# A change to a kernel

A Trainium2 kernel in raw Bass. Each change is traced through the code before it is run; then its result is given, and at the end why.

## The inputs

From the reference program:

~~~python
kernel_name = 'mk_gnn_preln_d2_gnn_r8_0da2e2'
~~~

The reference program's inputs, by name, type and shape:

~~~text
x: float32 [12500, 32]
src: int32 [200000]
dst: int32 [200000]
edge_attr_3: float32 [200000, 3]
L0_gnn_stn1_w: float32 [125, 1, 64]
L0_gnn_stn1_b: float32 [64]
L0_gnn_stn2_w: float32 [125, 64, 64]
L0_gnn_stn2_b: float32 [64]
L0_gnn_stn3_w: float32 [64, 64]
L0_gnn_stn3_b: float32 [64]
L0_gnn_stn4_w: float32 [64, 3]
L0_gnn_stn4_b: float32 [3]
L0_gnn_conv_w: float32 [125, 32, 32]
L0_gnn_conv_b: float32 [32]
L1_gnn_W_gat: float32 [32, 128]
L1_gnn_attn_l: float32 [4, 32]
L1_gnn_attn_r: float32 [4, 32]
L1_gnn_W_ih: float32 [96, 128]
L1_gnn_W_hh: float32 [96, 32]
L1_gnn_b_ih: float32 [96]
L1_gnn_b_hh: float32 [96]
~~~

## The kernel

This version passes the check below. Parts that the changes do not touch are left out, as marked.

~~~python
from contextlib import ExitStack
import concourse.bass as bass
from concourse import mybir
F32 = mybir.dt.float32
BF16 = mybir.dt.bfloat16
I32 = mybir.dt.int32
U32 = mybir.dt.uint32
ALU = mybir.AluOpType
ACT = mybir.ActivationFunctionType
X = mybir.AxisListType.X
P = 128
N = 12500
E = 200000
NB = -(-N // P)
NP = NB * P
NT = 1568
EP = P * NT
LAST = E - (P - 1) * NT
G = 8
NG = NT // G
WN = 4
NW = P // WN
NQ = NW // G
SPREADS = 4
ROW = 8
EPS = 1e-5
FEAT = 32
HID = 64
K = 125
HEADS = 4
BIG = 1e30
BT = 18
BANKS = 4
KEEP = 20
BROWS = BT * P
PARTS = (slice(0, 112), slice(112, P - 1))
TAIL = BROWS
SLOPE = 0.2
KNOTS = (1.0, -3.0, 2.0, -2.0)
PIECE = 112
PIECES = NT // PIECE
GW = FEAT + HEADS
RUN = 40
BLANK = 14
AT_RING = 4
AT_SLOT = 8
AT_TURNS = NT // (AT_RING * AT_SLOT)
AT_TURN_BITS = (AT_RING * AT_SLOT * P).bit_length() - 1
RING = 4
SET = 7
GW2 = NW // 2
SLOT_OF = (4, 4)
RWORDS = HID + KEEP
def bc(ap, shape):
    return ap.to_broadcast(shape)
class Chain:
    def __init__(self, eng, sem):
        self.eng, self.sem, self.n = eng, sem, 0
    def __call__(self, ins):
        self.n += 1
        ins.then_inc(self.sem, 1)
        self.eng.wait_ge(self.sem, self.n)
def allocators(nc, ctx):
    def sb(name, shape, dt=F32):
        return ctx.enter_context(nc.sbuf_tensor(name, shape, dt))
    def ps(name, shape, dt=F32):
        return ctx.enter_context(nc.psum_tensor(name, shape, dt))
    def sem(name):
        return ctx.enter_context(nc.semaphore(name))
    return sb, ps, sem
# ... lines 71 to 74 left out
        def _(pool):
            pool.iota(c.ramp_i[:, :], pattern=[[1, P]], base=0, channel_multiplier=0).then_inc(ready, 1)
            pool.iota(c.part_i[:, :], pattern=[[0, 1]], base=0, channel_multiplier=1).then_inc(ready, 1)
# ... lines 78 to 106 left out
    shape = [P, NB, FEAT]
# ... lines 108 to 119 left out
def node_view(dram, f):
    return dram.rearrange("(b p) f -> p b f", p=P)
# ... lines 122 to 154 left out
        def _(act):
            act.wait_ge(var_ready, 1)
            act.activation(stat[:, 2, :], stat[:, 1, :], ACT.Sqrt).then_inc(std_ready, 1)
# ... lines 158 to 183 left out
def count_and_prefix(nc, c, d, sem):
# ... lines 185 to 189 left out
    with nc.Block() as block, ExitStack() as ctx:
        sb, ps, _ = allocators(nc, ctx)
        lo_hot, hi_hot = sb("cnt_lo", [P, 2, G, P], BF16), sb("cnt_hi", [P, 2, G, NB], BF16)
        last_lo, last_hi = sb("cnt_last_lo", [P, PIECES, P], BF16), sb("cnt_last_hi", [P, PIECES, NB], BF16)
        piece, piece_at = sb("cnt_piece", [P, NB, PIECE], I32), sb("cnt_piece_at", [P, NB], U32)
# ... lines 195 to 215 left out
        def _(dve):
# ... lines 217 to 225 left out
            def prefix(k, cnt):
                chain(dve.tensor_copy(tot_sb[:, k, :], total[:, k * P:k * P + NB]))
                chain(dve.tensor_tensor_scan(c.scan[:, :], bc(c.ones[:, 0:1], [P, NB]), tot_sb[:, k, :], 0.0,
                                             ALU.mult, ALU.add))
                chain(dve.tensor_tensor(c.scan[:, :], c.scan[:, :], tot_sb[:, k, :], ALU.subtract))
                chain(dve.tensor_tensor(c.base[:, k, :], c.scan[:, :], within[:, k * P:k * P + NB], ALU.add))
# ... lines 232 to 237 left out
            with dve.Fori(0, NG // 2) as i:
                for u in range(2):
                    dve.wait_ge(free, i * 2 + u + 1)
                    at = bass.ds((i * 2 + u) * G, G)
                    dve.tensor_tensor(lo_hot[:, u, :, :], bc(c.ramp_bf[:, :].unsqueeze(1), [P, G, P]),
                                      bc(c.src_lo[:, at].unsqueeze(2), [P, G, P]), ALU.is_equal).then_inc(made, 1)
                    dve.tensor_tensor(hi_hot[:, u, :, :], bc(c.ramp_bf[:, 0:NB].unsqueeze(1), [P, G, NB]),
                                      bc(c.src_hi[:, at].unsqueeze(2), [P, G, NB]), ALU.is_equal).then_inc(made, 1)
            dve.wait_ge(counted, 3)
            chain(dve.tensor_copy(c.deg[:, :], count[0][:, 0:NB]))
            dve.sem_inc(pe_ready, 1)
            dve.wait_ge(fetched, NB * 16)
            for k in range(0, NB, SET):
                at = slice(k, k + SET)
                chain(dve.tensor_tensor(below[:, :, :], piece[:, at, :], bc(node_i[:, at].unsqueeze(2), [P, SET, PIECE]),
                                        ALU.is_lt))
                chain(dve.tensor_reduce(lower[:, at], below[:, :, :], X, ALU.add))
            chain(dve.scalar_tensor_tensor(start[:, 0:NB], c.base[:, 1, :], float(PIECE), lower[:, :], ALU.mult, ALU.add))
            chain(dve.memset(start[:, NB:NB + 1], float(EP)))
# ... lines 257 to 310 left out
            chain(dve.tensor_reduce(fullest[:, 1:2], over[:, :], X, ALU.add))
            chain(dve.tensor_copy(c.block_passes[:, 0:1], fullest[:, 1:2]))
            dve.wait_ge(act_c, 1)
            last = N // WN
            chain(dve.tensor_tensor(fill[:, 0:last], starts[:, 1:last + 1], starts[:, 0:last], ALU.subtract))
            chain(dve.tensor_reduce(fullest[:, 0:1], fill[:, 0:last], X, ALU.max))
            chain(dve.tensor_scalar(fullest[:, 1:2], fullest[:, 0:1], float(P - 1), float(P), ALU.add, ALU.max))
            chain(dve.tensor_copy(full_i[:, :], fullest[:, 1:2]))
            chain(dve.tensor_scalar(c.pass_count[:, 0:1], full_i[:, :], 7, None, ALU.logical_shift_right))
        @block.gpsimd
        def _(pool):
            pool.wait_ge(placed, 1)
            for b in range(NB):
                pool.indirect_dma_start(
                    out=piece[:, b, :], out_offset=None, in_=d.dst_key,
                    in_offset=bass.IndirectOffsetOnAxis(ap=piece_at[:, b:b + 1], axis=0)).then_inc(fetched, 16)
        @block.tensor
        def _(pe):
            pe.wait_ge(last_made, 2)
            for j in range(PIECES):
                last = pe.matmul(count[1][:, 0:NB], last_lo[:, j, :], last_hi[:, j, :], start=(j == 0),
                                 stop=(j == PIECES - 1))
            last.then_inc(counted, 1)
            pe.matmul(count[0][:, 0:NB], c.zeros[:, 0:P], c.zeros[:, 0:NB], start=True, stop=False).then_inc(free, 2)
            pe.wait_ge(pe_ready, 1)
            def sums(k, cnt):
                pe.matmul(total[:, k * P:k * P + NB], c.ones[:, :], cnt, start=True, stop=True)
                pe.matmul(within[:, k * P:k * P + NB], c.after[:, :], cnt, start=True, stop=True).then_inc(counted, 1)
            sums(1, c.base[:, 1, :])
            with pe.Fori(0, NG // 2) as i:
                for u in range(2):
                    pe.wait_ge(made, i * 4 + u * 2 + 2)
                    for j in range(G):
                        last = pe.matmul(count[0][:, 0:NB], lo_hot[:, u, j, :], hi_hot[:, u, j, :],
                                         start=False, stop=False, skip_group_check=True)
                    last.then_inc(free, 1)
            pe.matmul(count[0][:, 0:NB], c.zeros[:, 0:P], c.zeros[:, 0:NB], start=False, stop=True).then_inc(counted, 1)
            pe.wait_ge(pe_ready, 2)
            sums(0, c.deg[:, :])
            pe.wait_ge(pe_ready, 3)
            pe.transpose(turned[0:NB, 0:P], c.base[:, 0, :], c.ident[:, :])
            pe.matmul(after_ps[:, 0:NB], follow[:, :], start[:, 0:NB], start=True, stop=False)
            pe.matmul(after_ps[:, 0:NB], corner[:, :], start[:, 1:NB + 1], start=False, stop=True).then_inc(counted, 1)
            pe.wait_ge(pe_ready, 4)
            pe.transpose(turned[0:1, 2 * P:3 * P], most[:, :], c.ident[:, :]).then_inc(counted, 1)
        @block.sync
        def _(sp):
            sp.wait_ge(off_made, 1)
            sp.dma_start(d.off[0].rearrange("(b w) -> b w", w=NW), off[:, :]).then_inc(stored, 16)
            sp.wait_ge(stored, 16)
            sp.dma_start(starts[0:1, :], d.off[0].rearrange("(a w) -> a w", a=1)).then_inc(stored, 16)
            sp.wait_ge(stored, 32)
            sp.sem_inc(act_c, 1)
def sort_edges(nc, c, d, sem):
    hots_made = sem("rk_hots_made")
    turned = sem("rk_turned")
    lo_ready = sem("rk_lo_ready")
    cols_made = sem("rk_cols_made")
    rows_made = sem("rk_rows_made")
    looked = sem("rk_looked")
    updated = sem("rk_updated")
    table_ready = sem("rk_table_ready")
    sums = sem("rk_sums")
    place_made = sem("rk_place_made")
    rec_ready = sem("rk_rec_ready")
    scattered = c.scattered
    pool_turn = sem("rk_pool_turn")
    tail_made = sem("rk_tail_made")
    earlier_made = sem("rk_earlier_made")
    blank_made, blank_stored = sem("rk_blank_made"), sem("rk_blank_stored")
    with nc.Block() as block, ExitStack() as ctx:
        sb, ps, _ = allocators(nc, ctx)
        lo_hot, hi_hot = sb("rk_lo", [P, 2, G, P], BF16), sb("rk_hi", [P, 2, G, NB], BF16)
        lo_t = sb("rk_lo_t", [P, 2, G, P])
        table = sb("rk_table", [P, 2, NB])
        junk, junk_l = sb("rk_junk", [P, 2, G // 2, 3, P], BF16), sb("rk_junk_l", [P, 2, G, NB], BF16)
        earlier = sb("rk_earlier", [P, 2, P])
        in_tile, before = sb("rk_in_tile", [P, 2, G]), sb("rk_before", [P, 2, G])
        place = sb("rk_place", [P, 2, G], U32)
        rec = sb("rk_rec", [P, 2, G, ROW])
        cols = sb("rk_cols", [P, 2, G])
        tail = sb("rk_tail", [P, 2, TAIL // P // 2 * ROW])
        blank = sb("rk_blank", [P, BLANK, GW])
        lo_ps = ps("rk_lo_ps", [P, G, P], BF16)
        rows = ps("rk_rows_ps", [P, 2, G, P])
        look = ps("rk_look_ps", [P, 2, 512])
        run = ps("rk_run_ps", [P, 512])
        @block.vector
        def _(dve):
            def hots(g, u):
                at = bass.ds(g * G, G)
                dve.tensor_tensor(lo_hot[:, u, :, :], bc(c.ramp_bf[:, :].unsqueeze(1), [P, G, P]),
                                  bc(c.src_lo[:, at].unsqueeze(2), [P, G, P]), ALU.is_equal).then_inc(hots_made, 1)
                dve.tensor_tensor(hi_hot[:, u, :, :], bc(c.ramp_bf[:, 0:NB].unsqueeze(1), [P, G, NB]),
                                  bc(c.src_hi[:, at].unsqueeze(2), [P, G, NB]), ALU.is_equal).then_inc(hots_made, 1)
            dve.memset(tail[:, :, :], -1.0).then_inc(tail_made, 1)
            dve.memset(blank[:, :, :], 0.0).then_inc(blank_made, 1)
            dve.memset(earlier[:, 0, :], 1.0).then_inc(earlier_made, 1)
            dve.tensor_copy(earlier[:, 1, :], c.before[:, :]).then_inc(earlier_made, 1)
            dve.wait_ge(earlier_made, 2)
            dve.sem_inc(sums, 4)
            dve.sem_inc(place_made, 2)
            hots(0, 0)
            with dve.Fori(0, NG // 2) as i:
                for u in range(2):
                    g = i * 2 + u
                    dve.wait_ge(updated, g * (G // 2) + 1)
                    hots(g + 1, 1 - u)
                    dve.wait_ge(rows_made, g + 1)
                    dve.wait_ge(place_made, g + 1)
                    for j in range(G):
                        odd = j % 2
                        dve.scalar_tensor_tensor(
                            junk[:, u, j // 2, odd:2 * odd + 1, :], rows[:, u, j - odd:j + 1, :],
                            c.src[:, bass.ds(g * G + j, 1)], earlier[:, 1 - odd:2, :], ALU.is_equal, ALU.mult,
                            accum_out=in_tile[:, u, j:j + 1]).then_inc(sums, 1)
                        dve.wait_ge(looked, g * G + j + 1)
                        dve.tensor_tensor_reduce(junk_l[:, u, j, :], look[:, j % 2, 0:NB], hi_hot[:, u, j, :], 1.0, 0.0,
                                                 ALU.mult, ALU.add, before[:, u, j:j + 1]).then_inc(sums, 1)
                    dve.wait_ge(sums, (g + 1) * 2 * G + 4)
                    dve.wait_ge(scattered[u], i * (16 * G) + 16)
                    dve.tensor_tensor(place[:, u, :], in_tile[:, u, :], before[:, u, :], ALU.add)\
                        .then_inc(place_made, 1)
        @block.sync
        def _(sp):
            rows_v = d.rows4[0:EP, :].rearrange("(k p t) w -> k p (t w)", p=P, t=BLANK)
            sp.wait_ge(blank_made, 1)
            with sp.Fori(0, NT // BLANK) as k:
                sp.dma_start(rows_v[bass.ds(k, 1), :, :].rearrange("k p w -> (k p) w"),
                             blank[:, :, :].rearrange("p t w -> p (t w)")).then_inc(blank_stored, 16)
            sp.dma_start(d.rows4[EP:EP + P, :], blank[:, 0, :]).then_inc(blank_stored, 16)
            sp.dma_start(d.rows[EP:EP + P, :], blank[:, :, :].rearrange("p t w -> p (t w)")[:, 0:RWORDS])\
                .then_inc(blank_stored, 16)
            sp.wait_ge(blank_stored, (NT // BLANK + 2) * 16)
        @block.tensor
        def _(pe):
            def turn(g, u):
                pe.wait_ge(hots_made, g * 2 + 2)
                if not (isinstance(g, int) and g == 0):
                    pe.wait_ge(lo_ready, g * 4)
                for j in range(G):
                    last = pe.transpose(lo_ps[:, j, :], lo_hot[:, u, j, :], c.ident_bf[:, :])
                last.then_inc(turned, 1)
            def rows_of(g, u, k):
                if k == 0:
                    pe.wait_ge(cols_made, g + 1)
                for j in (2 * k, 2 * k + 1):
                    last = pe.matmul(rows[:, u, j, :], bc(cols[:, u, j:j + 1], [P, P]), c.ident[:, :],
                                     start=True, stop=True)
                if k == G // 2 - 1:
                    last.then_inc(rows_made, 1)
            pe.matmul(run[:, 0:NB], c.ident[:, :], c.base[:, 0, :], start=True, stop=True).then_inc(updated, 1)
            turn(0, 0)
            for k in range(G // 2):
                rows_of(0, 0, k)
            with pe.Fori(0, NG // 2) as i:
                for u in range(2):
                    g = i * 2 + u
                    for k in range(G // 2):
                        pe.wait_ge(lo_ready, g * 4 + k + 1)
                        pe.wait_ge(table_ready, g * (G // 2) + k + 1)
                        for j in (2 * k, 2 * k + 1):
                            last = pe.matmul(run[:, 0:NB], lo_hot[:, u, j, :], hi_hot[:, u, j, :],
                                             start=False, stop=True, skip_group_check=True)
                        last.then_inc(updated, 1)
                        for j in (2 * k, 2 * k + 1):
                            pe.wait_ge(sums, g * 2 * G + 2 * j + 2)
                            pe.matmul(look[:, j % 2, 0:NB], lo_t[:, u, j, :], table[:, k % 2, :],
                                      start=True, stop=True).then_inc(looked, 1)
                        if k == 1:
                            turn(g + 1, 1 - u)
                        rows_of(g + 1, 1 - u, k)
        @block.scalar
        def _(act):
            def take_cols(g, u):
                act.activation(cols[:, u, :], c.src[:, bass.ds(g * G, G)], ACT.Copy).then_inc(cols_made, 1)
            def take_lo(u, q):
                act.activation(lo_t[:, u, 2 * q:2 * q + 2, :], lo_ps[:, 2 * q:2 * q + 2, :], ACT.Copy)\
                    .then_inc(lo_ready, 1)
            take_cols(0, 0)
            act.wait_ge(updated, 1)
            act.activation(table[:, 0, :], run[:, 0:NB], ACT.Copy).then_inc(table_ready, 1)
            act.wait_ge(turned, 1)
            for q in range(4):
                take_lo(0, q)
            with act.Fori(0, NG // 2) as i:
                for u in range(2):
                    g = i * 2 + u
                    act.wait_ge(rows_made, g + 1)
                    take_cols(g + 1, 1 - u)
                    act.wait_ge(scattered[u], i * (16 * G) + 16)
                    act.activation(rec[:, u, :, :], c.rec[:, bass.ds(g * G, G), :], ACT.Copy).then_inc(rec_ready, 1)
                    for k in range(G // 2):
                        act.wait_ge(updated, g * (G // 2) + k + 2)
                        act.activation(table[:, (k + 1) % 2, :], run[:, 0:NB], ACT.Copy).then_inc(table_ready, 1)
                        if k == 2:
                            act.wait_ge(turned, g + 2)
                        if k >= 2:
                            take_lo(1 - u, 2 * k - 4)
                            take_lo(1 - u, 2 * k - 3)
        @block.gpsimd
        def _(pool):
            pool.wait_ge(tail_made, 1)
            for u in range(2):
                at = EP + u * (TAIL // 2)
                pool.dma_start(d.rec[at:at + TAIL // 2, :].rearrange("(p t) w -> p (t w)", p=P), tail[:, u, :])\
                    .then_inc(scattered[u], 16)
            with pool.Fori(0, NG // 2) as i:
                for u in range(2):
                    g = i * 2 + u
                    pool.wait_ge(place_made, g + 3)
                    pool.wait_ge(rec_ready, g + 1)
                    pool.sem_inc(pool_turn, 1)
                    for j in range(G):
                        pool.indirect_dma_start(
                            out=d.rec, out_offset=bass.IndirectOffsetOnAxis(ap=place[:, u, j:j + 1], axis=0),
                            in_=rec[:, u, j, :], in_offset=None).then_inc(scattered[u], 16)
            for u in range(2):
                pool.wait_ge(scattered[u], (NG // 2) * 16 * G + 16)
def block_loop(eng, passes, body, before=None, end=None):
    n = eng.value_load(passes, min_val=1, max_val=EP // BROWS + 1)
    with eng.Fori(0, n) as o:
        if before is not None:
            before(o)
        with eng.Fori(0, NB // 2) as h:
            for u in range(2):
                body(h * 2 + u, o * (NB // 2) + h, u)
        if end is not None:
            end(o)
class Offsets:
    def __init__(self, sb, sem, name, first, n, count):
        self.first, self.count = first, count
        self.now = sb(f"{name}_off_now", [1, n], I32)
        self.ready = sem(f"{name}_off_ready")
        self.taken = sem(f"{name}_off_taken")
    def load(self, sp):
        sp.dma_start(self.now[0:1, :], self.first).then_inc(self.ready, 16)
    def next_pass(self, sp, o):
        sp.wait_ge(self.ready, o + 16)
        sp.sem_inc(self.taken, 1)
    def step(self, dve, o):
        dve.wait_ge(self.ready, o + 16)
        dve.tensor_scalar(self.now[:, :], self.now[:, :], float(self.count), float(EP), ALU.add, ALU.min)\
            .then_inc(self.ready, 1)
        dve.wait_ge(self.ready, o + 17)
        dve.sem_inc(self.taken, 1)
def hat_sides(act, c, pos, hat, sides, bend, bent, count, ready):
    for j, knot, scale in ((0, 0, -4.0), (4, 1, 4.0)):
        act.activation(hat[:, :, :, j], pos, ACT.Relu, bias=c.knots[:, knot:knot + 1], scale=scale)
    for k, knot, scale in ((0, 2, -4.0), (1, 3, 4.0)):
        act.activation(sides[:, :, :, k], pos, ACT.Relu, bias=c.knots[:, knot:knot + 1], scale=scale)
    act.activation(bend, pos, ACT.Abs, bias=c.knots[:, 3:4], scale=4.0).then_inc(bent, 1)
    act.wait_ge(bent, count)
    act.activation(hat[:, :, :, 2], bend, ACT.Relu, bias=c.knots[:, 0:1], scale=-1.0).then_inc(ready, 1)
def conv_of_ones(nc, c, d, sem, conv_out):
    loaded = [sem(f"c1_loaded{u}") for u in range(2)]
    weight_loaded = sem("c1_weight")
    seq = sem("c1_seq")
    mark_made = sem("c1_mark_made")
    basis_made = sem("c1_basis_made")
    summed = sem("c1_summed")
    sums_taken = sem("c1_sums_taken")
    mixed = sem("c1_mixed")
    added = sem("c1_added")
    cleared = sem("c1_cleared")
    copied = sem("c1_copied")
    kept = sem("c1_kept")
    indexed = sem("c1_indexed")
# ... lines 579 to 582 left out
    with nc.Block() as block, ExitStack() as ctx:
# ... lines 584 to 591 left out
        mark = sb("c1_mark", [P, 2, BT, P])
        sums = sb("c1_sums", [K, 2, P])
        wsb = sb("c1_w", [K, HID])
        offsets = Offsets(sb, sem, "c1", c.block_start[0:1, 0, :], NB, BROWS)
# ... lines 596 to 598 left out
        def _(sp):
            offsets.load(sp)
            sp.dma_start(wsb[:, :], d.stn1_w.rearrange("k i o -> k (i o)")).then_inc(weight_loaded, 16)
            def next_pass(o):
                offsets.next_pass(sp, o)
            def body(b, pair, u):
                sp.wait_ge(summed, pair * 2 + u + 1)
                sp.wait_ge(copied, (pair * 2 + u) * 2 + 2)
                off = sp.value_load(offsets.now[0:1, bass.ds(b, 1)], min_val=0, max_val=EP)
                sp.dma_start(rin[:, u, :, :], d.rec[bass.ds(off, BROWS), :].rearrange("(p t) w -> p t w", t=BT))\
                    .then_inc(loaded[u], 16)
            block_loop(sp, c.block_passes[:, 0:1], body, before=next_pass)
# ... lines 611 to 619 left out
                def after_step(n):
                    dve.wait_ge(seq, item * steps + n)
                def make_mark(t):
                    w = slice(t, t + half)
                    dve.tensor_tensor(mark[:, u, w, :], bc(rel[:, w].unsqueeze(2), [P, half, P]),
                                      bc(c.ramp[:, :].unsqueeze(1), [P, half, P]), ALU.is_equal).then_inc(mark_made, 1)
                def make_basis(t):
                    w = slice(t, t + half)
                    dve.tensor_tensor(basis[:, u, w, :, :],
                                      bc(plane[:, u, w, :, :].rearrange("p t a b -> p t (a b)").unsqueeze(3),
                                         [P, half, 25, 5]),
                                      bc(hat[:, u, w, 2, :].unsqueeze(2), [P, half, 25, 5]), ALU.mult)\
                        .then_inc(basis_made, 1)
# ... lines 633 to 651 left out
            def next_pass(o):
                dve.wait_ge(kept, o * (NB * 16) + (NB * 16 + 32))
                offsets.step(dve, o)
            block_loop(dve, c.block_passes[:, 0:1], body, end=next_pass)
        @block.tensor
        def _(pe):
            pe.wait_ge(weight_loaded, 16)
            pe.matmul(back[0][0:1, 0:1], c.zeros[:, 0:1], c.zeros[:, 0:1], start=True, stop=True).then_inc(summed, 2)
            def mix(b, item, u):
                pe.wait_ge(added, item + 1)
                pe.matmul(back[u][:, 0:HID], c.ident[:, :],
                          conv_out[:, bass.ds(b, 1), :].rearrange("p b o -> p (b o)"), start=True, stop=False)
                pe.wait_ge(sums_taken, item + 3)
                pe.matmul(back[u][:, 0:HID], sums[:, u, :], wsb[:, :], start=False, stop=True).then_inc(mixed, 1)
            def body(b, pair, u):
                item = pair * 2 + u
# ... lines 668 to 680 left out
        def _(act):
# ... lines 682 to 687 left out
            def take(b, item, u):
                act.wait_ge(mixed, item + 1)
                act.activation(conv_out[:, bass.ds(b, 1), :].rearrange("p b o -> p (b o)"), back[u][:, 0:HID], ACT.Copy)\
                    .then_inc(added, 1)
            def prepare(b, pair, u):
                item = pair * 2 + u
                act.wait_ge(loaded[u], pair * 16 + 16)
                act.wait_ge(kept, item * 16 + 16)
                act.activation(keep[:, u, :, 0:1], rin[:, u, :, 0:1], ACT.Copy).then_inc(copied, 1)
                act.activation(keep[:, u, :, 1:4], rin[:, u, :, 2:5], ACT.Copy).then_inc(copied, 1)
                hat_sides(act, c, rin[:, u, :, 2:5], hat[:, u, :, :, :], sides[:, u, :, :, :], bend[:, u, :, :], bent,
                          item + 1, sides_made)
            def store(b, pair, u):
                item = pair * 2 + u
                act.wait_ge(copied, item * 2 + 6)
                act.wait_ge(hats_made, item * 2 + 2)
                act.wait_ge(kept, item * 16 + 32)
                act.sem_inc(act_turn, 1)
                off = act.value_load(offsets.now[0:1, bass.ds(b, 1)], min_val=0, max_val=EP)
                act.dma_start(d.rows[bass.ds(off, BROWS), HID:HID + KEEP].rearrange("(p t) w -> p t w", t=BT),
                              keep[:, u, :, :]).then_inc(kept, 16)
            def take_sums(item, u):
                act.wait_ge(summed, item + 3)
                act.activation(sums[:, u, :], acc[u][:, 0:P], ACT.Copy).then_inc(sums_taken, 1)
            n = act.value_load(c.block_passes[:, 0:1], min_val=1, max_val=EP // BROWS + 1)
            with act.Fori(0, n) as o:
# ... lines 714 to 730 left out
            act.wait_ge(indexed, 16)
def flow_conv(nc, c, d, sem, name, turn, table, width, feats, outs, weight, conv_out, moved):
    first_word = HID - width
    words = width + (KEEP if moved is None else 4)
# ... lines 735 to 768 left out
    with nc.Block() as block, ExitStack() as ctx:
        sb, ps, _ = allocators(nc, ctx)
        ring = sb(f"{name}_ring", [P, RING, slot, width])
        at = sb(f"{name}_at", [P, 2, RING, slot], U32)
        rin = sb(f"{name}_rin", [P, 2, GW2, words])
        rel = sb(f"{name}_rel", [P, GW2])
# ... lines 775 to 777 left out
        spread = sb(f"{name}_spread_sb", [P, 2, GW2, feats, WN])
        sums = sb(f"{name}_sums", [K, feats, P])
        wsb = sb(f"{name}_w", [K, feats, outs])
        mix_sb = sb(f"{name}_mix_sb", [P, P])
# ... lines 782 to 804 left out
        def _(pool):
            rows_v = d.rows[0:EP, first_word:HID].rearrange("(t p) w -> p t w", p=P)
            def take_places(t, h):
                pool.tensor_copy(at[:, h, :, :].rearrange("p u g -> p (u g)"), c.dst_at[:, bass.ds(t * tiles, tiles)])\
                    .then_inc(at_made, 1)
            def gather_slot(h, u):
                for j in range(slot):
                    pool.indirect_dma_start(
                        out=ring[:, u, j, :], out_offset=None, in_=table,
                        in_offset=bass.IndirectOffsetOnAxis(ap=at[:, h, u, j:j + 1], axis=0)).then_inc(gathered[u], 16)
            def store_slot(t, u):
                pool.wait_ge(gathered[u], t * (16 * slot) + 16 * slot)
                pool.sem_inc(pool_turn, 1)
                pool.dma_start(rows_v[:, bass.ds(t * tiles + u * slot, slot), :], ring[:, u, :, :]).then_inc(stored[u], 16)
            def slot_done(t, u):
                pool.wait_ge(stored[u], t * 16 + 16)
                pool.sem_inc(done, 1)
            def turn_of_slots(t, h, first=False, last=False):
                pool.wait_ge(at_made, t + 1)
                pool.sem_inc(pool_turn, 1)
                for u in range(RING):
                    gather_slot(h, u)
                    if u == 2 and not last:
                        take_places(t + 1, 1 - h)
                    if not (first and u == 0):
                        store_slot(t if u else t - 1, (u - 1) % RING)
                    if not (first and u < 2):
                        slot_done(t if u >= 2 else t - 1, (u - 2) % RING)
# ... lines 833 to 844 left out
        def _(sp):
# ... lines 846 to 853 left out
            def load_windows(o, b):
# ... lines 855 to 857 left out
                for q in range(2):
                    sp.wait_ge(spread_made, (o * NB + b) * (2 * pieces) + (q + 1) * pieces)
                    for half in range(2):
                        _, offs = nc.values_load_multi_w_load_instructions(
                            offsets.now[0:1, bass.ds(b * NW + (q * 2 + half) * G, G)], engines=(sp.engine,),
                            min_val=0, max_val=EP,
                            skip_runtime_bounds_check_because="prefix sums of EP counts, kept under EP by a pass's step")
                        for w in range(G):
                            sp.dma_start(rin[:, q, half * G + w, :],
# ... lines 867 to 883 left out
        def _(dve):
# ... lines 885 to 889 left out
            if moved is None:
# ... lines 891 to 893 left out
                dve.tensor_scalar(b3_neg[:, :], b3[:, :], -1.0, None, ALU.mult).then_inc(b_neg, 1)
            def follow(k, item, at):
                if moved is not None:
                    return
                if at == (0, 3):
                    dve.wait_ge(added, item + 2)
                    dve.scalar_tensor_tensor(v1[:, :], conv_out[:, bass.ds(k, 1), :].rearrange("p b o -> p (b o)"),
                                             c.rdeg[:, bass.ds(k, 1)], bias2[:, :], ALU.mult, ALU.add).then_inc(b_scaled, 1)
                elif at == (1, 1):
                    dve.wait_ge(b_lifted, item * 2 + 2)
                    dve.wait_ge(b_turned, item + 1)
                    dve.scalar_tensor_tensor(hid2[:, :], over1[:, :], -1.0, fall1[:, :], ALU.add, ALU.add)\
                        .then_inc(b_hidden, 1)
                elif at == (1, 7):
                    dve.wait_ge(b_opened, item * 2 + 3)
                    dve.wait_ge(b_moved, item + 1)
# ... lines 910 to 913 left out
                def after_step(n):
                    dve.wait_ge(seq, m * steps + n)
                def make_spread(*ks):
                    for k in ks:
                        w = slice(k * 2, k * 2 + 2)
                        dve.tensor_tensor(spread[:, q, w, :, :], bc(mark[:, q, w, :].unsqueeze(2), [P, 2, feats, WN]),
                                          bc(rin[:, q, w, 0:feats].unsqueeze(3), [P, 2, feats, WN]), ALU.mult)\
                            .then_inc(spread_made, 1)
                        dve.wait_ge(spread_made, (m + 2) * pieces + k + 1)
                        if not (isinstance(b, int) and b == 0):
                            follow(b - 1, item - 1, (q, k))
                def make_mark():
                    dve.tensor_tensor(mark[:, q, :, :], bc(rel[:, :].unsqueeze(2), [P, GW2, WN]),
                                      c.window_ramp[:, 2 * q:2 * q + 2, :, :].rearrange("p a g r -> p (a g) r"),
                                      ALU.is_equal).then_inc(seq, 1)
                def make_plane(h):
                    dve.tensor_tensor(plane[:, q, :, :, :], bc(h[:, :, 0, :].unsqueeze(3), [P, GW2, 5, 5]),
                                      bc(h[:, :, 1, :].unsqueeze(2), [P, GW2, 5, 5]), ALU.mult).then_inc(seq, 1)
                def make_basis(h):
                    for w in (slice(0, G), slice(G, GW2)):
                        dve.tensor_tensor(basis[:, q, w, :, :],
                                          bc(plane[:, q, w, :, :].rearrange("p g a b -> p g (a b)").unsqueeze(3),
                                             [P, G, 25, 5]),
                                          bc(h[:, w, 2, :].unsqueeze(2), [P, G, 25, 5]), ALU.mult)\
                            .then_inc(basis_made, 1)
                        if w.start == 0:
                            dve.wait_ge(basis_made, m * 2 + 1)
# ... lines 941 to 999 left out
        def _(pe):
            pe.sem_inc(summed, 2 * pieces)
            pe.wait_ge(weight_loaded, 16)
            def follow(item, k, at):
                if moved is not None:
                    return
                if at == (1, 2):
                    pe.wait_ge(b_hidden, item + 1)
                    pe.wait_ge(b_copied, item + 1)
                    pe.sem_inc(b_pe_turn, 1)
                    pe.transpose(turn_ps[0:HID, 0:P], hid2[:, :], c.ident[:, :]).then_inc(b_turned, 1)
                elif at == (1, 4):
                    pe.wait_ge(b_copied, item + 2)
                    pe.wait_ge(b_opened, item * 2 + 1)
                    pe.sem_inc(b_pe_turn, 1)
                    pe.matmul(deep_ps[0:HID, 0:P], w3[:, :], hid2_t[:, :], start=True, stop=True).then_inc(b_mixed, 1)
                elif at == (2, 0):
                    pe.wait_ge(b_deep, item + 1)
                    pe.wait_ge(b_rowed, item * 3 + 1)
# ... lines 1019 to 1041 left out
            def after(b, item):
                pe.wait_ge(taken, (item + 1) * (2 * pieces) + BANKS)
                each = feats // strips
                for i in range(each):
                    for k in range(strips):
                        f = k * each + i
                        last = pe.matmul(mix[k * outs:(k + 1) * outs, 0:P], wsb[:, f, :], sums[:, f, :],
                                         start=(i == 0), stop=(i == each - 1))
                last.then_inc(mixed, 1)
# ... lines 1051 to 1069 left out
        def _(act):
            act.sem_inc(taken, BANKS)
            def follow(k, item, at):
                if moved is not None:
                    return
                if at == (0, 5):
                    act.wait_ge(b_scaled, item + 1)
                    act.activation(under1[:, :], v1[:, :], ACT.Relu, scale=-1.0).then_inc(b_bent, 1)
                    act.activation(over1[:, :], v1[:, :], ACT.Relu).then_inc(b_lifted, 1)
                    act.wait_ge(b_bent, item + 1)
                    act.activation(fall1[:, :], under1[:, :], ACT.Exp, scale=-1.0).then_inc(b_lifted, 1)
                elif at == (1, 2):
                    act.wait_ge(b_turned, item + 2)
                    act.activation(hid2_t[:, :], turn_ps[0:HID, 0:P], ACT.Copy).then_inc(b_copied, 1)
                elif at == (1, 4):
                    act.wait_ge(b_mixed, item + 1)
                    act.activation(under2[:, :], deep_ps[0:HID, 0:P], ACT.Relu, bias=b3_neg[:, 0:1], scale=-1.0)\
# ... lines 1087 to 1089 left out
                    act.activation(fall2[:, :], under2[:, :], ACT.Exp, scale=-1.0).then_inc(b_opened, 1)
                elif at == (2, 0):
                    act.wait_ge(b_stored, item * 32 + 32)
                    act.activation(row[:, 0:FEAT], c.h[:, bass.ds(k, 1), :].rearrange("p b f -> p (b f)"), ACT.Copy)\
# ... lines 1094 to 1109 left out
            with act.Fori(0, n) as o:
                def take_sums(b, q):
                    item = o * NB + b
                    for pp in range(q * pieces, (q + 1) * pieces):
                        act.wait_ge(summed, item * (2 * pieces) + 2 * pieces + pp + 1)
                        act.activation(
                            sums[:, :, pp * 2 * WN:(pp + 1) * 2 * WN].rearrange("p f (k n) -> p k f n", n=WN),
                            acc[pp % BANKS][:, 0:pair].rearrange("p (k f n) -> p k f n", k=2, n=WN), ACT.Copy)\
                            .then_inc(taken, 1)
                        if not (isinstance(b, int) and b == 0):
                            follow(b - 1, item - 1, (q, pp - q * pieces))
                def take_block(b):
                    item = o * NB + b
                    act.wait_ge(mixed, item + 1)
                    act.activation(mix_sb[0:strips * outs, :], mix[0:strips * outs, 0:P], ACT.Copy)\
                        .then_inc(mixed_taken, 1)
                    act.wait_ge(turned, item + 1)
                    act.activation(conv_out[:, bass.ds(b, 1), :].rearrange("p b o -> p (b o)"), back[:, 0:outs],
                                   ACT.Copy).then_inc(added, 1)
                def make_sides(b, q):
                    if moved is not None:
                        m = (o * NB + b) * 2 + q
                        act.wait_ge(placed, m + 1)
                        hat_sides(act, c, pos[:, q, :, :], hat[:, q, :, :, :], sides[:, q, :, :, :], bend[:, :, :], bent,
                                  m + 1, sides_made)
                def block_of(b):
                    make_sides(b, 1)
                    take_sums(b, 0)
                    if not (isinstance(b, int) and b == NB - 1):
                        make_sides(b + 1, 0)
                    take_sums(b, 1)
                    take_block(b)
                    if not (isinstance(b, int) and b == 0):
                        follow(b - 1, o * NB + b - 1, (2, 0))
# ... lines 1144 to 1153 left out
def broadcast_row(row, n):
    return bc(row.rearrange("(a n) -> a n", a=1), [P, n])
def elu(dve, chain, act_turn, act_done, turn, v, low):
    chain(dve.tensor_scalar(low, v, 0.0, None, ALU.min))
    dve.sem_inc(act_turn, 1)
    dve.wait_ge(act_done, turn)
    chain(dve.scalar_tensor_tensor(v, v, 0.0, low, ALU.max, ALU.add))
    chain(dve.tensor_scalar(v, v, -1.0, None, ALU.add))
def conv_to_hidden(nc, c, d, sem, name, hid, bias_dram, table):
    loaded, chain_sem = sem(f"{name}_loaded"), sem(f"{name}_chain")
    low_ready, exp_ready, stored, made = (sem(f"{name}_{x}") for x in ("low", "exp", "stored", "made"))
    with nc.Block() as block, ExitStack() as ctx:
# ... lines 1166 to 1169 left out
        def _(sp):
            sp.dma_start(bias[:, :], broadcast_row(bias_dram, HID)).then_inc(loaded, 16)
            if table is not None:
                sp.wait_ge(made, 1)
                sp.dma_start(node_view(table, HID), hid).then_inc(stored, 16)
                sp.wait_ge(stored, 16)
        @block.scalar
        def _(act):
            act.wait_ge(low_ready, 1)
            act.activation(low[:, :, :], low[:, :, :], ACT.Exp).then_inc(exp_ready, 1)
        @block.vector
        def _(dve):
            chain = Chain(dve, chain_sem)
            chain(dve.tensor_scalar(c.rdeg[:, :], c.deg[:, :], 1.0, None, ALU.max))
            chain(dve.reciprocal(c.rdeg[:, :], c.rdeg[:, :]))
            chain(dve.tensor_tensor(hid, hid, bc(c.rdeg[:, :].unsqueeze(2), [P, NB, HID]), ALU.mult))
            dve.wait_ge(loaded, 16)
            chain(dve.tensor_tensor(hid, hid, bc(bias[:, :].unsqueeze(1), [P, NB, HID]), ALU.add))
            elu(dve, chain, low_ready, exp_ready, 1, hid, low[:, :, :])
            dve.sem_inc(made, 1)
def second_norm(nc, c, d, sem):
# ... lines 1191 to 1195 left out
    with nc.Block() as block, ExitStack() as ctx:
# ... lines 1197 to 1203 left out
        h_t = sb("n2_ht", [FEAT, cols])
        table = sb("n2_table", [P, NB, GW])
        turned_ps, score_ps = ps("n2_tp", [FEAT, 1024]), ps("n2_sp", [P, 512])
        @block.sync
        def _(sp):
            sp.dma_start(bias[:, :], broadcast_row(d.conv_b, FEAT)).then_inc(loaded, 16)
            sp.dma_start(wg[:, :], d.W_gat).then_inc(loaded, 16)
            for k, a in enumerate((d.attn_l, d.attn_r)):
                sp.dma_start(attn[:, k, :], bc(a.rearrange("(a h) f -> a (h f)", a=1), [FEAT, HEADS * FEAT]))\
                    .then_inc(loaded, 16)
            sp.wait_ge(made, 1)
            sp.dma_start(node_view(d.gat_table, GW), table[:, :, :]).then_inc(stored, 16)
            sp.wait_ge(stored, 16)
        @block.scalar
        def _(act):
            act.wait_ge(var_ready, 1)
            act.activation(stat[:, 2, :], stat[:, 1, :], ACT.Sqrt).then_inc(std_ready, 1)
            for s in range(NB // SET):
                act.wait_ge(turned, s + 1)
                if s:
                    act.wait_ge(scored, s)
                act.activation(h_t[:, :], turned_ps[:, 0:cols], ACT.Copy).then_inc(copied, 1)
# ... lines 1226 to 1242 left out
        def _(dve):
# ... lines 1244 to 1255 left out
            dve.sem_inc(normed, 1)
            chain(dve.tensor_copy(table[:, :, 0:FEAT], c.h[:, :, :]))
            for s in range(NB // SET):
                dve.wait_ge(scored, s + 1)
                chain(dve.tensor_copy(c.elr[:, s * SET:(s + 1) * SET, :],
                                      score_ps[:, 0:8 * SET].rearrange("p (j k) -> p j k", k=8)))
                dve.sem_inc(scored_taken, 1)
            chain(dve.tensor_copy(table[:, :, FEAT:GW], c.elr[:, :, 0:HEADS]))
            dve.sem_inc(made, 1)
def attention_flow(nc, c, d, sem, out):
# ... lines 1266 to 1280 left out
    HALF = NB // 2
    full = (N // P) * P
    with nc.Block() as block, ExitStack() as ctx:
# ... lines 1284 to 1296 left out
        prod = sb("at_prod", [P, 2, RUN + 1, HEADS, FEAT])
        sums = sb("at_sums", [P, 2, P])
        wih, whh = sb("gr_wih", [H3, P]), sb("gr_whh", [H3, FEAT])
        wih_t, whh_t = sb("gr_wih_t", [P, P]), sb("gr_whh_t", [FEAT + 1, P])
        bias = sb("gr_bias", [FEAT + 1, 2, H3])
        wg, wg_t, both = sb("gr_wg", [P, P]), sb("gr_wg_t", [P, P]), sb("gr_both", [P, P])
# ... lines 1303 to 1311 left out
        def _(sp):
            key_v = d.src_key[0:EP, :].rearrange("(s p j) w -> s p (j w)", p=P, j=AT_SLOT)
            rows_v = d.rows4[0:EP, :].rearrange("(s p j) w -> s p (j w)", p=P, j=AT_SLOT)
            def load_places(s, u):
                sp.dma_start(place[:, u, :].bitcast(F32), key_v[bass.ds(s, 1), :, :].rearrange("s p j -> (s p) j"))\
                    .then_inc(placed[u], 16)
# ... lines 1318 to 1325 left out
            for h in range(HEADS):
                at = slice(h * FEAT, (h + 1) * FEAT)
                sp.dma_start(wg[at, at], d.W_gat[:, at]).then_inc(wg_loaded, 16)
            n = sp.value_load(c.run_passes[0:1, 0:1], min_val=1, max_val=EP // RUN + 1)
            with sp.Fori(0, n) as o:
# ... lines 1331 to 1356 left out
            def gather_turn(o, t):
                for u in range(AT_RING):
                    pool.wait_ge(placed[u], (o * AT_TURNS + t) * 16 + 16)
                    pool.wait_ge(stored[u], (o * AT_TURNS + t) * 16 + 16)
                    pool.sem_inc(pool_turn, 1)
                    for j in range(AT_SLOT):
                        pool.indirect_dma_start(
                            out=ring[:, u, j, :], out_offset=None, in_=d.gat_table,
                            in_offset=bass.IndirectOffsetOnAxis(ap=place[:, u, j:j + 1], axis=0)).then_inc(gathered[u], 16)
# ... lines 1366 to 1406 left out
        def _(dve):
# ... lines 1408 to 1474 left out
            def body(b, item, v):
                def after_step(k):
                    dve.wait_ge(seq, item * steps + k)
# ... lines 1478 to 1520 left out
                dve.wait_ge(added, item + (NB - 1))
                dve.tensor_reduce(sums[:, v, :], prod[:, v, :, :, :].rearrange("p s h f -> p (h f) s"), X, ALU.add)\
                    .then_inc(summed, 1)
            n = dve.value_load(c.run_passes[0:1, 0:1], min_val=1, max_val=EP // RUN + 1)
# ... lines 1525 to 1527 left out
                def attend(i):
                    for v in range(2):
                        dve.wait_ge(run_loaded[v], i * 16 + 16)
                    dve.tensor_copy(run_at[:, :], runs[:, bass.ds(i * 2 + 2, 2)]).then_inc(run_at_made, 1)
                    for v in range(2):
                        body(i * 2 + v, o * NB + i * 2 + v, v)
# ... lines 1534 to 1549 left out
        def _(act):
            act.sem_inc(added, NB)
            def weigh(item, v):
                act.wait_ge(exp_ready, item * 2 + 2)
                act.activation(weight[:, v, :, :], weight[:, v, :, :], ACT.Exp).then_inc(exp_done, 1)
            def take(b, item, v):
                act.wait_ge(summed, item + 3)
                act.activation(c.acc[:, bass.ds(b, 1), 0:P].rearrange("p b f -> p (b f)"), sums[:, v, :], ACT.Copy)\
                    .then_inc(added, 1)
            def lift(item):
                act.wait_ge(turned, item + 2)
                act.activation(x_t[:, :, :].rearrange("p v n -> p (v n)"), x_ps[:, 0:2 * P], ACT.Copy)
                act.activation(h_t[0:FEAT, :, :].rearrange("p v n -> p (v n)"), h_ps[:, 0:2 * P], ACT.Copy).then_inc(copied, 1)
            def open_gates(item):
                act.wait_ge(mixed, item + 1)
                act.activation(rz[:, :, :], g_ps[:, :, 0:2 * FEAT], ACT.Sigmoid).then_inc(opened, 1)
                act.wait_ge(shaped, item + 1)
                act.activation(cand[:, :, :], cand[:, :, :], ACT.Tanh).then_inc(curved, 1)
                act.wait_ge(least, item * 4 + 2)
                act.activation(decay[:, :, :], low[:, :, :], ACT.Exp).then_inc(decayed, 1)
# ... lines 1570 to 1615 left out
def gnn(nc, ins, out):
# ... lines 1617 to 1623 left out
    def dram(name, shape, dt=F32):
        return nc.dram_tensor(name, shape, dt).ap()
# ... lines 1626 to 1631 left out
    with ExitStack() as top:
# ... lines 1633 to 1638 left out
        def phase(build, *args):
            own = []
            def phase_sem(name):
                own.append(nc.alloc_semaphore(name=name))
                return own[-1]
            build(nc, c, d, phase_sem, *args)
            nc.all_engine_barrier()
            nc.clear_and_free_semaphores(own)
            nc.all_engine_barrier()
# ... lines 1648 to 1650 left out
        c.ident, c.before, c.after = sb("ident", [P, P]), sb("before", [P, P]), sb("after", [P, P])
# ... lines 1652 to 1688 left out
def kernel(**inputs):
# ... lines 1690 to 1694 left out
    for name, value in inputs.items():
        a = np.ascontiguousarray(value)
        arrays[f"in_{name}"] = a
        ins[name] = nc.dram_tensor(f"in_{name}", a.shape, mybir.dt.from_np(a.dtype), kind="ExternalInput").ap()
    out = nc.dram_tensor("out", (N, FEAT), F32, kind="ExternalOutput").ap()
# ... lines 1700 to 1703 left out
~~~

## The check

Each version is built for the chip and then run in the instruction-level simulator with its race detector on. The run must end, and the outputs must be finite and agree with the reference within bounds. A version can fail by a data race, a semaphore race, a deadlock, NaN or inf, wrong values, a read of memory that it has not written, or a refusal by the build. The simulator fills memory that was never written with NaN and refuses most reads of bytes that still belong to an earlier tile.

## Change 1, to the kernel above

~~~diff
--- before.py
+++ after.py
@@ -408,7 +408,7 @@
             dve.memset(earlier[:, 0, :], 1.0).then_inc(earlier_made, 1)
             dve.tensor_copy(earlier[:, 1, :], c.before[:, :]).then_inc(earlier_made, 1)
             dve.wait_ge(earlier_made, 2)
-            dve.sem_inc(sums, 4)
+            dve.sem_inc(sums, 6)
             dve.sem_inc(place_made, 2)
             hots(0, 0)
             with dve.Fori(0, NG // 2) as i:
@@ -425,9 +425,9 @@
                             c.src[:, bass.ds(g * G + j, 1)], earlier[:, 1 - odd:2, :], ALU.is_equal, ALU.mult,
                             accum_out=in_tile[:, u, j:j + 1]).then_inc(sums, 1)
                         dve.wait_ge(looked, g * G + j + 1)
-                        dve.tensor_tensor_reduce(junk_l[:, u, j, :], look[:, j % 2, 0:NB], hi_hot[:, u, j, :], 1.0, 0.0,
+                        dve.tensor_tensor_reduce(junk_l[:, u, j, :], look[:, j // 2 % 2, odd * P:odd * P + NB], hi_hot[:, u, j, :], 1.0, 0.0,
                                                  ALU.mult, ALU.add, before[:, u, j:j + 1]).then_inc(sums, 1)
-                    dve.wait_ge(sums, (g + 1) * 2 * G + 4)
+                    dve.wait_ge(sums, (g + 1) * 2 * G + 6)
                     dve.wait_ge(scattered[u], i * (16 * G) + 16)
                     dve.tensor_tensor(place[:, u, :], in_tile[:, u, :], before[:, u, :], ALU.add)\
                         .then_inc(place_made, 1)
@@ -473,9 +473,10 @@
                             last = pe.matmul(run[:, 0:NB], lo_hot[:, u, j, :], hi_hot[:, u, j, :],
                                              start=False, stop=True, skip_group_check=True)
                         last.then_inc(updated, 1)
+                        pe.wait_ge(sums, g * 2 * G + 4 * k + 2)
                         for j in (2 * k, 2 * k + 1):
-                            pe.wait_ge(sums, g * 2 * G + 2 * j + 2)
-                            pe.matmul(look[:, j % 2, 0:NB], lo_t[:, u, j, :], table[:, k % 2, :],
+                            at = j % 2 * P
+                            pe.matmul(look[:, k % 2, at:at + NB], lo_t[:, u, j, :], table[:, k % 2, :],
                                       start=True, stop=True).then_inc(looked, 1)
                         if k == 1:
                             turn(g + 1, 1 - u)
~~~

### Trace

1. The hunks, all in `sort_edges`:
- VectorE preset `sem_inc(sums, 4)` becomes 6.
- The `tensor_tensor_reduce` reads `look[:, j // 2 % 2, odd*P:odd*P+NB]` instead of `look[:, j % 2, 0:NB]`.
- The end-of-group wait on `sums` goes from +4 to +6.
- TensorE has one wait per pair, `sums >= 16g + 4k + 2`, and the per-j wait is removed.
- The matmul writes `look[:, k % 2, at:at+NB]` with `at = j % 2 * P`.

2. Layout. `look = ps("rk_look_ps", [P, 2, 512])` is fp32, so each index of dim 1 is 2 KiB. The Trainium skill, page "PSUM — Partial Sum Buffer", gives 2 KiB as one bank. NB = 98. Even j uses columns 0:98 (bytes 0 to 391) and odd j uses columns 128:226 (bytes 512 to 903). Both lie inside the 512 columns of one bank, all 128 partitions. No allocation grows. The reduce still has one PSUM input, since `hi_hot` is in SBUF.

3. Do writer and reader agree? For j in (2k, 2k+1), j // 2 = k and `odd*P` = `j % 2 * P`. Tile j = 5 is written at bank 0, columns 128:226 (k = 2), and read at `5 // 2 % 2` = 0, columns 128:226. The read of j follows `wait_ge(looked, g*G + j + 1)`, which the matmul of j itself increments, so the bytes are written first. Both matmuls carry `start=True, stop=True`. The second clears the bank's written-bits but leaves the first's data, and nothing accumulates into `look`, so the values hold.

4. The count of `sums`. Let J = 8g + j. Each J adds 2, so in VectorE's order the `scalar_tensor_tensor` of J brings `sums` to 2J + 7 and the reduce of J to 2J + 8. The end wait asks for 16(g+1) + 6. For g = 0 that is 22, and the reduce of J = 7 gives 14 + 8 = 22. For g = 195 it is 3142, and J = 1567 gives 3134 + 8 = 3142. The +6 matches the new preset.

5. Does TensorE overwrite a bank before its earlier contents are read? Pair k holds J0 = 8g + 2k, and the wait is 2·J0 + 2.
- Solving 2J + 8 = 2·J0 + 2 gives J = J0 − 3, the odd member of the pair two back, which is the last reader of bank k % 2.
- g = 0, k = 0 waits for 2 and k = 1 waits for 6. The preset meets both, and both banks are fresh.
- g = 0, k = 2 waits for 10, the reduce of J = 1 in bank 0.
- g = 1, k = 0 waits for 18, the reduce of J = 5 in bank 0.
- g = 195, k = 3 waits for 3134, the reduce of J = 1563 in bank 1.

Reuse across pairs is closed by the new wait.

6. Can the waits deadlock? The new wait asks for J0 − 3. The old waits, with preset 4 and the reduce of J giving 2J + 6, asked for J − 2. The new requirement is earlier, and the reduce of J0 − 3 needs only `looked` values from matmuls already issued. No cycle is added.

7. Inside one pair: is the read of even J kept apart from the write of J + 1?
- TensorE issues the matmul of J0 into bank k % 2, columns 0:98, `.then_inc(looked, 1)`. The matmul of J0 + 1 follows into the same bank, columns 128:226, with no wait between them.
- VectorE reads J0 after `dve.wait_ge(looked, g * G + j + 1)`, a value reached by the completion of the J0 matmul alone.
- g = 0, j = 0: the wait is `looked >= 1`. The matmul of j = 1 raises it to 2, which VectorE waits for only before the reduce of j = 1.
- The other VectorE waits before that read do not help. `updated >= 1` comes from the first `run` matmul, `rows_made >= 1` from `rows_of(0, 0, 3)`, and `place_made >= 1` from the preset. All precede the `look` matmuls.
- In the other direction, the matmul of j = 1 waited only for `sums >= 2`, not for the reduce of j = 0, which gives 8.

Before the change, j and j + 1 sat in different banks. Now a VectorE read and a TensorE write touch bank 0, in all four quadrants, with no semaphore between them. The Trainium skill, page "PSUM — Partial Sum Buffer", states that two engines on one bank and quadrant collide even at disjoint columns, and that guarding must go by bank and not by address. This is an unordered bank conflict, first met at g = 0, k = 0, and repeated for every even j up to J = 1566.

8. Remaining places. The read of odd J follows both matmuls of its pair, and the next write to that bank waits per step 5. `table[:, k % 2, :]`, `lo_t`, `run` and their waits are unchanged. `sums` has one incrementing engine.

9. Weighing. Indices, counts and cross-pair reuse hold, and no deadlock or unwritten read appears. One fault remains: the reduce of `look[:, 0, 0:98]` is unordered with the matmul into `look[:, 0, 128:226]`. The missing order exists on every schedule. The bytes are disjoint, so the values could survive in simulation if only addresses were compared. The check counts bank conflicts as races, so the forecast is a data race by PSUM bank conflict in the first group.

Verdict before the run: it fails with a data race (chance of passing: 10 in 100).

### Result

The version failed with a data race.

~~~text
PsumBankConflict: PSUM bank conflict (core 0): DVE READ(rk_look_ps) and the earlier PE WRITE(rk_look_ps) both use PSUM bank 5, partitions 0-31, and nothing orders them: the earlier instruction is PE instruction #1613 and engine DVE is only synchronized with PE instructions through #1612.
Prior Instruction I-1212 :  PE Matmult out=[dt.float32@rk_look_ps_set+128:[[1024, 128], [1, 98]]] in=[dt.float32@rk_table_set:[[196, 128], [1, 98]], dt.float32@rk_lo_t_set+128:[[2048, 128], [1, 128]]] start_tensor_calc=True stop_tensor_calc=True tile_size=(128, 128) tile_position=(0, 0)  update:S[rk_looked]++1
Current Instruction I-971 : DVE TENSOR_TENSOR_REDUCE wait:S[rk_looked]>=R[DVE_tmp_968] out=[dt.bfloat16@rk_junk_l_set:[[1568, 128], [1, 98]], dt.float32@rk_before_set:[[16, 128], [1, 1]]] in=[dt.float32@rk_look_ps_set:[[1024, 128], [1, 98]], dt.bfloat16@rk_hi_set:[[1568, 128], [1, 98]], 0, 1] isa_opcode=174 verify=True op_name=TENSOR_TENSOR_REDUCE rd1_en=True subdim=0 shape=CustomDveShape.TTSS imm2=0.0 row=1 perf_max=0 stateful=False 
~~~

## Trying a fix

Step 7 found this: in bank 5, PE #1613 is the matmul into `rk_look_ps` at +128, while DVE is synchronized only through #1612, the even-column matmul. The even reduce must wait for both matmuls of its pair; waiting there keeps TensorE's single pair wait.

~~~diff
--- before.py
+++ after.py
@@ -425,5 +425,5 @@
                             c.src[:, bass.ds(g * G + j, 1)], earlier[:, 1 - odd:2, :], ALU.is_equal, ALU.mult,
                             accum_out=in_tile[:, u, j:j + 1]).then_inc(sums, 1)
-                        dve.wait_ge(looked, g * G + j + 1)
+                        dve.wait_ge(looked, g * G + (j - odd + 2))
                         dve.tensor_tensor_reduce(junk_l[:, u, j, :], look[:, j // 2 % 2, odd * P:odd * P + NB], hi_hot[:, u, j, :], 1.0, 0.0,
                                                  ALU.mult, ALU.add, before[:, u, j:j + 1]).then_inc(sums, 1)
~~~

Both reads of a pair now wait for `looked` at 8g + 2k + 2, so both writes precede them. The last value is 1568, which TensorE reaches. Its pair wait needs only reads of the pair two back, so no cycle forms. The looser `sums` wait also guards `rows`: at k = 0 it covers 16g - 4 VectorE increments, past every reader of the bank that `rows_of(g + 1, 1 - u, 0)` rewrites. The remaining risk is small. Chance of passing: 93 in 100.

The patched version passed the check.

It was not run on a chip. The patch cures the fault: both matmuls of a pair now finish before either reduce of that pair reads the bank. It gives up only the overlap of the even tile's reduce with the odd tile's matmul, and the change's single pair wait stays. The pass tested all hunks together, so none is proven alone.

## Why change 1 failed

The rule that decides the case is in the Trainium skill, page "PSUM — Partial Sum Buffer": two engines on one bank and quadrant collide even at disjoint columns, so guarding goes by bank and quadrant, not by address. Before the change, `look[:, j % 2, 0:NB]` put neighbouring tiles in different banks, and the wait for one matmul sufficed.

A chip would be harmed where the two overlap in time: that page reports `PSUM_COLLISION`, status 1004 and mostly wrong reads (not run on a chip).

The trace in hindsight. The forecast was right, and step 7 decided it. The doubt in step 9, whether disjoint bytes might escape a comparison by address, is settled: the message reports the conflict by bank and partitions 0-31. Steps 4 to 6 on `sums` hold, since the patched version keeps those lines and passed. No step rested on left-out lines.

To carry over. When a change packs two matmul outputs into one PSUM bank, recheck each reader's wait: every TensorE write to the same bank and quadrants must be ordered before or after the read, by the reader's wait or by TensorE's, and not only the write of the columns it reads.
